# Two dense graph layers with residual norms and hyperbolic tangent maps

A Trainium2 kernel in raw Bass, and a series of changes to it. Each change is traced through the code, then its result is given.

The sync engine streams pairs of 128-row adjacency tiles, 1024 columns wide, into a ring of buffers. In layer 0 the tensor engine multiplies them with the node features in `xA` into `Y`, panel by panel for 8 panels of 32 pairs, while the vector engine sums degrees in `dsum`. After each panel the vector, scalar and tensor engines form the residual, its norm, the tangent vectors in `xtA` and the row and column scores, with `E` and `yb` reused from step to step. Layer 1 works in units of one tile: the scalar engine takes sigmoids of the scores, the vector and Pool engines multiply them with loaded tiles, and the tensor engine accumulates in `outp`. Counting semaphores order every handover, and in layer 1 `slot_free` guards the reuse of each PSUM slot.

## The inputs

The reference program's inputs, by name, type and shape:

~~~text
x: float32 [8192, 128]
adj: float32 [8192, 8192]
L0_gnn_t: float32 [1]
L0_gnn_alpha: float32 [1]
L0_gnn_W: float32 [128, 128]
L0_gnn_b: float32 [128]
L1_gnn_w_par: float32 [256]
L1_gnn_b_par: float32 [1]
L1_gnn_w_chi: float32 [256]
L1_gnn_b_chi: float32 [1]
~~~

## The kernel

This version passes the check below. Parts that the changes do not touch are left out, as marked.

~~~python
from contextlib import ExitStack
import concourse.bass as bass
from concourse import mybir
F32 = mybir.dt.float32
ALU = mybir.AluOpType
ACT = mybir.ActivationFunctionType
N = 8192
P = 128
D = 128
BP = 1024
NPAN = N // BP
TPP = BP // P
BANK = 512
GC = 512
GT = GC // P
NG = N // GC
TURNED = 0
LN_EPS = 1e-5
MIN_NORM = 1e-15
CLIP = 1.0 - 1e-7
MAXNORM = 1.0 - 1e-5
CH = 2 * BP
UPP = N // P
PPP = UPP // 2
PAIRS = NPAN * PPP
EARLY = 3
RING = 7
EXTRA = 3
CB = 3
KB = 3
SB = 3
PE_LAG = 2
# ... lines 33 to 35 left out
T_LOADX, T_SCALEX = 25, 29
T_UNITS = 22
T_OWN = 27
LATE_PE = {2: T_DEG, 6: T_LIN, 27: T_TURN, 31: T_PRP, 34: T_ROWS}
LATE_ACT = {14: T_STD, 17: T_X1, 19: T_SQ, 21: T_NRM, 24: T_LN, 27: T_XT, 32: T_XTT, 39: T_COPY}
LATE_DVE = {5: T_INV, 10: T_RES, 11: T_STATS, 14: T_RSTD, 21: T_LOGA, 24: T_FAC, 34: T_PRCR}
def early_groups():
    groups = []
    for a in range(NPAN - 1):
        for p in range(min(EARLY, a + 1)):
            groups.append((p, range(0 if p == a else a * TPP, (a + 1) * TPP), a))
    return groups
def plan():
    unit_at, units, ends, waiting = {}, [], [], []
    groups = early_groups()
    for k, (p, tiles, a) in enumerate(groups):
        for jt in tiles:
            waiting.append((k, p, jt, (a + 1) * PPP + (T_OWN if p == a else T_UNITS)))
    for g in range(PAIRS):
        if waiting and waiting[0][3] <= g:
            k, p, jt, _ = waiting.pop(0)
            unit_at[g] = len(units)
# ... lines 58 to 76 left out
UNIT_AT, UNIT, N_EARLY, GROUPS, ENDS = plan()
UNITS = len(UNIT)
GROUP_START = {0: 0} | {ENDS[k - 1] + 1: k for k in range(1, len(ENDS))}
LATE0 = N_EARLY
TURN = 4
BLOCK = [n for n in range(N_EARLY, UNITS) if UNIT[n][1] >= EARLY and UNIT[n][2] // TPP == UNIT[n][1]]
OWN = [n for i, n in enumerate(BLOCK) if i % TPP < TURN]
OWN_AT = {n: i for i, n in enumerate(OWN)}
BLOCK_AT = {n: i // TPP for i, n in enumerate(BLOCK)}
def is_first(n):
    return n in GROUP_START
def is_end(n):
    return ENDS[UNIT[n][0]] == n
def finals():
    out, base = [], {}
    for k, (p, tiles, a) in enumerate(GROUPS):
        if a == NPAN - 1:
            base[p] = ENDS[k] + 1
    for p in range(EARLY, NPAN):
        out.append((p, base[p]))
        if p - EARLY < EARLY:
            out.append((p - EARLY, base[p] + 34))
    return out
FINALS = finals()
FIN_OF = {p: k for k, (p, _) in enumerate(FINALS)}
F_EVAC, F_SQUARE, F_NORMS, F_NORMS_SLOT, F_ROOT, F_FLOOR, F_INV, F_RSTD, F_SHIFT, F_TANH, F_MAPPED, F_INV2, F_SCALES, \
    F_NORM, F_TURN, F_SLOT, F_ADD, F_STATS, F_AGGR = 3, 4, 4, 6, 7, 8, 9, 9, 11, 12, 13, 14, 16, 14, 16, 18, 19, 20, 28
F_EPS = 30
F_STORE = 36
L_ROOT, L_RSTD, L_SHIFT, L_NORM = 34, 36, 37, 40
F_STEPS = 9
def f_steps(k, i):
    return k * F_STEPS + i
SLOT_TWO, SLOT_THREE = LATE0, LATE0 + 41
# ... lines 111 to 133 left out
SLOT_OF_UNIT, SLOT_OF_NORMS, SLOT_OF_FINAL = slot_plan()
ROWS_GONE = max(k for k, (p, _, a) in enumerate(GROUPS) if p == 2 and a < NPAN - 1)
# ... lines 136 to 160 left out
LOADS = load_plan()
LOAD_OF = {(kind, j): (e, c) for kind, j, e, _, c in LOADS}
# ... lines 163 to 178 left out
ROWS_OF = row_plan()
def rows_of(n):
    k, p, _ = UNIT[n]
    return ROWS_OF[(p, "early")] if GROUPS[k][2] < NPAN - 1 else ROWS_OF[k]
# ... lines 183 to 196 left out
EVAC_AT_PAIR, EVAC_AT_UNIT = evac_plan()
ADDED = [sum(p < EARLY and p < a < NPAN - 1 for p, _, a in GROUPS[:k]) for k in range(len(GROUPS))]
ADDED_ALL = ADDED[-1]
ROW_LOAD_AT = {}
# ... lines 201 to 203 left out
MORE = LATE0 + 16
def buffer_of(n, few):
    if n < MORE:
        return n % few, n - few if n >= few else None
    k = (n - MORE) % (few + 1)
    return (few, n - few - 1 if n > MORE else None) if k == 0 else ((MORE + k - 1) % few, n - few - 1)
APART = {n for n in range(MORE + 8, UNITS) if n % 8 == 2 and n not in OWN_AT}
SUMS = [n + 1 - sum(m in APART for m in range(n + 1)) for n in range(UNITS)]
LAST_OF_EARLY = {ENDS[k]: k for k, (p, _, a) in enumerate(GROUPS) if p < EARLY and a == NPAN - 1}
GROUP_OF_FINAL = [max(k for k, (q, _, _) in enumerate(GROUPS) if q == p) for p, _ in FINALS]
def adj_resnorm_kernel(nc, x_g, xT, g_blk, a_blk, WT, b_row, alpha, w_par, b_par, w_chi, b_chi, out):
    with ExitStack() as ctx:
        def sb(name, shape):
            return ctx.enter_context(nc.sbuf_tensor(name, shape, F32))
        def sem(name):
            return ctx.enter_context(nc.semaphore(name))
        ring = sb("ring", [P, RING * CH])
        xA = sb("xA", [P, N])
        xtA = sb("xtA", [P, N])
        acc = sb("acc", [P, EARLY * BP])
        scores = sb("scores", [P, 3, 2, BP])
        chi_few = sb("chi", [P, CB, BP])
        keys_few = sb("keys", [P, KB, BP])
        dsum = sb("dsum", [P, 2 * BP])
        yb = sb("yb", [P, BP])
        taken = sb("taken", [P, BP])
        res = sb("res", [P, BP])
        xTt = yb
        rows = xTt[0:2, :]
        prcr = sb("prcr", [P, UPP * 2])
        ones = sb("ones", [P, 1])
        ident = sb("ident", [P, P])
        WTs = sb("WTs", [P, D])
        wl = sb("wl", [P, 2])
        wr = sb("wr", [P, 2])
        bpc = sb("bpc", [P, 2])
        bpc2 = sb("bpc2", [P, 2 * TPP])
        bb = sb("bb", [P, D])
        alph = sb("alph", [P, 1])
        oma = sb("oma", [P, 1])
        epsc = sb("epsc", [P, 1])
        mv = sb("mv", [P, TPP, 2])
        bst = sb("bst", [P, TPP, 6])
        small = sb("small", [P, 20, TPP])
        (std, rstd, ss, nrm, nrm2, clp, om, rom, tt2, uu, lnu, um1, zz, ums, l1p,
         dg, sf, rc, inv, mb) = [small[:, k, :] for k in range(20)]
# ... lines 250 to 256 left out
        def entry(e):
            if e == RING + EXTRA:
                return scores[:, 2, :, :].rearrange("p k c -> p (k c)")
            return ring[:, e * CH:(e + 1) * CH] if e < RING else xA[:, (e - RING) * CH:(e - RING + 1) * CH]
        def chi(n):
            b, _ = buffer_of(n, CB)
            return chi_few[:, b, :] if b < CB else xA[:, EXTRA * CH:EXTRA * CH + BP]
        def keys(n):
            return keys_few[:, n % KB, :]
        own_par = [taken[:, :], xA[:, EXTRA * CH + BP:EXTRA * CH + 2 * BP]]
        def natural_of_own(n, k):
            return loaded("nat", (BLOCK[BLOCK_AT[n] * TPP] + k) // 2), k % 2
        def loaded(kind, j):
            e, c = LOAD_OF[(kind, j)]
            return entry(e), r_in[e], 16 * c
        def columns(t, k):
            at = k // 2 * 2 * P + k % 2
            return t[:, at:at + 2 * P - 1:2]
        def half(t, n):
            return t[:, (n % 2) * BP:(n % 2 + 1) * BP]
        ps = [ctx.enter_context(nc.psum_tensor(f"ps{k}", [P, CH], F32)) for k in range(2)]
        slots = [ps[0][:, 0:BP], ps[0][:, BP:CH], ps[1][:, 0:BP]]
        Y, E = slots[0], slots[1]
        outp = ps[1][:, BP:CH]
        plcl_d = nc.dram_tensor("plcl_d", [2, N], F32)
        const_in = sem("const_in")
        ident_ready = sem("ident_ready")
        oma_ready = sem("oma_ready")
        bpc2_ready = sem("bpc2_ready")
        x_in = [sem(f"x_in{G}") for G in range(NG)]
        r_in = [sem(f"r_in{e}") for e in range(RING + EXTRA + 1)]
        l_in = [sem(f"l_in{k}") for k in range(3)]
        l0_used = sem("l0_used")
        deg_added = sem("deg_added")
        folded = sem("folded")
        deg_ready = sem("deg_ready")
        dve_step = sem("dve_step")
        inv_ready = sem("inv_ready")
        xT_in = sem("xT_in")
        xTs_scaled = sem("xTs_scaled")
        y_evac = sem("y_evac")
        h_ready = sem("h_ready")
        res_ready = sem("res_ready")
# ... lines 300 to 306 left out
        ln_ready = sem("ln_ready")
        fac_ready = sem("fac_ready")
        xt_ready = sem("xt_ready")
        xTp_ready = sem("xTp_ready")
        xTt_ready = sem("xTt_ready")
        prp_ready = sem("prp_ready")
        prcr_ready = sem("prcr_ready")
        rowp_ready = sem("rowp_ready")
        rows_ready = sem("rows_ready")
        rows_out = sem("rows_out")
        c_ready = sem("c_ready")
        p_ready = sem("p_ready")
        own_turned = sem("own_turned")
# ... lines 320 to 343 left out
        N_CONST = 9
        def slot_free(eng, before):
            kind, i = before
            if kind == "unit" and i in APART:
                eng.wait_ge(m1_ready, i + 1)
            elif kind == "unit":
                eng.wait_ge(k_ready, SUMS[i])
            elif kind == "norms":
                eng.wait_ge(f_norm, i + 1)
            elif kind == "final":
                eng.wait_ge(v_ready, i + 1)
            elif kind == "layer 0":
                eng.wait_ge(y_evac, NPAN)
            else:
                eng.wait_ge(rows_ready, NPAN)
                eng.wait_ge(prcr_ready, NPAN)
        block = ctx.enter_context(nc.Block())
        @block.sync
        def _(sp):
            def wait_free(e, before):
                if before is None:
                    if e == RING + EXTRA:
                        sp.wait_ge(c_ready, ENDS[ROWS_GONE] + 1)
                        sp.wait_ge(p_ready, ENDS[ROWS_GONE] + 1)
                    elif e >= RING:
                        sp.wait_ge(l0_used, PAIRS)
                    return
                kind, j = before
                if kind == "pair":
                    sp.wait_ge(l0_used, j + 1)
                    sp.wait_ge(deg_added, j + 2 if j % PPP == 0 else j + 1)
                elif kind == "trn":
                    sp.wait_ge(m1_ready, 2 * j + 2)
                else:
                    sp.wait_ge(m2_ready, 2 * j + 2)
                    if 2 * j in BLOCK_AT:
                        sp.wait_ge(own_turned, (BLOCK_AT[2 * j] + 1) * TURN)
            def store(k):
                p, _ = FINALS[k]
                sp.wait_ge(o_ready, k + 1)
                sp.dma_start(out[p * BP:(p + 1) * BP, :].rearrange("(c p t) d -> p c (t d)", p=P, t=2),
                             x1f[k % 2][:, :].rearrange("p (c e) -> p c e", e=2 * D)).then_inc(out_done, 16)
            for kind, j, e, before, _ in LOADS:
# ... lines 387 to 389 left out
                else:
                    n = 2 * j
                    _, p, jt = UNIT[n]
                    at = jt % TPP * P
                    src = (g_blk if kind == "trn" else a_blk)[jt // TPP, p, at:at + 2 * P, :]
                    if kind == "nat":
                        for k, (_, b) in enumerate(FINALS):
                            if n == b + F_STORE and k > 0:
                                store(k - 1)
                if kind == "pair" and j in (2, 4):
                    sp.wait_ge(x_in[j // 2 - 1], 64)
                wait_free(e, before)
                sp.dma_start(entry(e), src.rearrange("(p t) c -> p (t c)", t=2)).then_inc(r_in[e], 16)
            store(NPAN - 2)
            half_panel = TPP // 2 * P
            for h, there, count in ((0, o_ready, NPAN), (1, o_half, 1)):
                at = (NPAN - 1) * BP + h * half_panel
                sp.wait_ge(there, count)
                sp.dma_start(out[at:at + half_panel, :].rearrange("(c p t) d -> p c (t d)", p=P, t=2),
                             x1f[(NPAN - 1) % 2][:, h * half_panel:(h + 1) * half_panel]
                             .rearrange("p (c e) -> p c e", e=2 * D)).then_inc(out_done, 16)
            sp.wait_ge(out_done, 16 * (NPAN + 1))
        @block.gpsimd
        def _(pool):
            pool.memset(ones[:, :], 1.0).then_inc(ident_ready, 1)
            pool.memset(epsc[:, :], LN_EPS).then_inc(ident_ready, 1)
            pool.memset(ident[:, :], 0.0).then_inc(ident_ready, 1)
            pool.wait_ge(ident_ready, 3)
            pool.affine_select(out=ident[:, :], in_=ident[:, :], compare_op=ALU.not_equal, fill=1.0, base=0,
                               pattern=[[-1, P]], channel_multiplier=1).then_inc(ident_ready, 1)
            def fold(r):
                pool.wait_ge(deg_added, (r + 1) * PPP)
                pool.tensor_tensor(out=dsum[:, 0:BP], in0=dsum[:, 0:BP], in1=dsum[:, BP:2 * BP],
                                   op=ALU.add).then_inc(folded, 1)
            def second_product(n):
                t, here, count = loaded("nat", n // 2)
                pool.wait_ge(here, count)
                pool.wait_ge(c_ready, n + 1)
                pool.tensor_tensor(out=chi(n), in0=chi(n), in1=half(t, n),
                                   op=ALU.mult).then_inc(m2_ready, 1)
            def add_taken(k):
                p, _, a = GROUPS[k]
                if a == p:
                    return
                at = acc[:, p * BP:(p + 1) * BP]
                pool.wait_ge(out_evac, k + 1)
                pool.tensor_tensor(out=at, in0=taken[:, :], in1=at, op=ALU.add).then_inc(acc_added, 1)
            def norm_floor(k):
                at = slice(k * TPP, (k + 1) * TPP)
                pool.wait_ge(f_norm, k + 1)
                pool.tensor_scalar(s_nm[:, at], s_n[:, at], MIN_NORM, None, ALU.max).then_inc(f_step, 1)
            def mapped_norm(k):
                at = slice(k * TPP, (k + 1) * TPP)
                pool.wait_ge(f_step, f_steps(k, 2))
                pool.wait_ge(f_tanh, k + 1)
                pool.tensor_tensor(out=s_s1[:, at], in0=s_th[:, at], in1=s_rn[:, at], op=ALU.mult).then_inc(f_step, 1)
                pool.wait_ge(f_step, f_steps(k, 3))
                pool.tensor_tensor(out=s_n2[:, at], in0=s_s1[:, at], in1=s_n[:, at], op=ALU.mult).then_inc(f_step, 1)
                pool.wait_ge(f_step, f_steps(k, 4))
                pool.tensor_scalar(s_n2[:, at], s_n2[:, at], MIN_NORM, None, ALU.max).then_inc(f_step, 1)
                pool.tensor_tensor(out=s_s1[:, at], in0=s_s1[:, at], in1=factors(k), op=ALU.mult).then_inc(f_step, 1)
            def factors(k):
                p, _ = FINALS[k]
                return s_fac[:, p * TPP:(p + 1) * TPP]
            def epsilon(k):
                at = slice(k * TPP, (k + 1) * TPP)
                pool.tensor_tensor(out=s_e[:, at], in0=factors(k), in1=factors(k), op=ALU.mult).then_inc(e_ready, 1)
                pool.wait_ge(e_ready, 2 * k + 1)
                pool.tensor_scalar(s_e[:, at], s_e[:, at], LN_EPS, None, ALU.mult).then_inc(e_ready, 1)
            def add_epsilon(k):
                at = slice(k * TPP, (k + 1) * TPP)
                pool.wait_ge(e_ready, 2 * k + 2)
                pool.wait_ge(fvar_ready, k + 1)
                pool.tensor_tensor(out=s_e[:, at], in0=mvf[:, at, 1], in1=s_e[:, at], op=ALU.add).then_inc(ve_ready, 1)
            def scales(k):
                at = slice(k * TPP, (k + 1) * TPP)
                pool.wait_ge(f_step, f_steps(k, 7))
                pool.tensor_scalar(s_s[:, at], s_s[:, at], MAXNORM, 1.0, ALU.mult, ALU.min).then_inc(f_step, 1)
                pool.wait_ge(f_step, f_steps(k, 8))
                pool.tensor_tensor(out=s_s[:, at], in0=s_s1[:, at], in1=s_s[:, at], op=ALU.mult).then_inc(f_step, 1)
            def shift(k):
                at = slice(k * TPP, (k + 1) * TPP)
                pool.wait_ge(rs_ready, k + 1)
                pool.tensor_tensor(out=s_mb[:, at], in0=mvf[:, at, 0], in1=s_rs[:, at], op=ALU.mult).then_inc(mb_raw, 1)
                pool.wait_ge(mb_raw, k + 1)
                pool.tensor_scalar(s_mb[:, at], s_mb[:, at], -1.0, None, ALU.mult).then_inc(bias_ready, 1)
            def final(k, i):
                if i == F_FLOOR:
# ... lines 478 to 513 left out
        def _(act):
            def load_xT(r):
                if r > 0:
                    act.wait_ge(h_ready, r)
                    act.wait_ge(prp_ready, r)
                    act.wait_ge(rowp_ready, r)
                    act.wait_ge(rows_out, 16 * r)
                act.dma_start(yb[:, :], xT[:, r * BP:(r + 1) * BP]).then_inc(xT_in, 16)
            def scale_xT(r):
                act.wait_ge(xT_in, 16 * (r + 1))
                act.wait_ge(oma_ready, 1)
                act.activation(yb[:, :], yb[:, :], ACT.Copy, scale=oma[:, 0:1]).then_inc(xTs_scaled, 1)
            def deviation(r):
                act.wait_ge(var_ready, r + 1)
                act.activation(std, mv[:, :, 1], ACT.Sqrt, bias=epsc[:, 0:1]).then_inc(std_ready, 1)
            def normalise(r):
                act.wait_ge(mb_ready, r + 1)
                for k in range(TPP):
                    ins = act.activation(res[:, k * D:(k + 1) * D], res[:, k * D:(k + 1) * D], ACT.Identity,
                                         bias=mb[:, k:k + 1], scale=rstd[:, k:k + 1])
                ins.then_inc(x1_ready, 1)
                act.wait_ge(x1_ready, r + 1)
            def squares(r):
                act.wait_ge(h_ready, r + 1)
                for k in range(TPP):
                    ins = act.activation(xTt[:, k * D:(k + 1) * D], res[:, k * D:(k + 1) * D], ACT.Square,
                                         accum_out=ss[:, k:k + 1])
                ins.then_inc(ss_ready, 1)
            def norms(r):
                act.wait_ge(ss_ready, r + 1)
                act.activation(nrm, ss, ACT.Sqrt).then_inc(nrm_ready, 1)
            def logarithm(r):
                act.wait_ge(u_ready, r + 1)
                act.activation(lnu, uu, ACT.Ln).then_inc(ln_ready, 1)
            def tangent(r):
                act.wait_ge(fac_ready, r + 1)
                for k in range(TPP):
                    at = r * BP + k * D
                    ins = act.activation(xtA[:, at:at + D], res[:, k * D:(k + 1) * D], ACT.Copy, scale=s_fac[:, r * TPP + k:r * TPP + k + 1])
                ins.then_inc(xt_ready, 1)
            def copy_turned_tangent(r):
                act.wait_ge(xTp_ready, r + 1)
                act.wait_ge(ss_ready, r + 1)
                act.activation(xTt[:, :], E, ACT.Copy).then_inc(xTt_ready, 1)
            def copy_rows(r):
                act.wait_ge(rowp_ready, r + 1)
                act.activation(rows.rearrange("a (c p t) -> a c t p", p=P, t=2),
                               E[0:2, :].rearrange("a (c t p) -> a c t p", p=P, t=2), ACT.Copy).then_inc(rows_ready, 1)
                act.wait_ge(rows_ready, r + 1)
                act.dma_start(plcl_d[:, r * BP:(r + 1) * BP], rows).then_inc(rows_out, 16)
            def load_rows(p, b):
                act.wait_ge(rows_out, 16 * (p + 1))
                for k in range(2):
                    act.dma_start(scores[:, b, k, :], plcl_d[k:k + 1, p * BP:(p + 1) * BP].to_broadcast([P, BP])) \
                        .then_inc(l_in[b], 16)
            def passage(r, tick):
                if tick == T_LOADX and r + 1 < NPAN:
                    load_xT(r + 1)
                if tick == T_SCALEX and r + 1 < NPAN:
                    scale_xT(r + 1)
                if tick == T_STD:
                    deviation(r)
                if tick == T_X1:
                    normalise(r)
                if tick == T_SQ:
                    squares(r)
                if tick == T_NRM:
                    norms(r)
                if tick == T_LN:
                    logarithm(r)
                if tick == T_XT:
                    tangent(r)
                if tick == T_XTT:
                    copy_turned_tangent(r)
                if tick == T_COPY:
                    copy_rows(r)
                if tick == T_LOADL and r < EARLY:
                    load_rows(r, r)
            def sigmoids(n):
# ... lines 593 to 601 left out
                elif b == CB:
                    act.wait_ge(l0_used, PAIRS)
                    act.wait_ge(res_ready, NPAN)
                act.activation(chi(n), scores[:, row, 1, :], ACT.Sigmoid,
                               bias=prcr[:, 2 * jt + 1:2 * jt + 2]).then_inc(c_ready, 1)
                if n in OWN_AT:
                    i = OWN_AT[n]
                    if i >= 2:
                        act.wait_ge(m1_ready, OWN[i - 2] + 1)
                    elif i == 1:
                        act.wait_ge(l0_used, PAIRS)
                        act.wait_ge(res_ready, NPAN)
                    else:
# ... lines 615 to 621 left out
                act.activation(dst, scores[:, row, 0, :], ACT.Sigmoid,
                               bias=prcr[:, 2 * jt:2 * jt + 1]).then_inc(p_ready, 1)
            def next_rows(k):
                b, _, e = ROWS_OF[k]
                act.wait_ge(c_ready, e + 1)
                act.wait_ge(p_ready, e + 1)
                load_rows(GROUPS[k][0], b)
            def take_out(k):
                p, _, a = GROUPS[k]
                act.wait_ge(kt_used, ENDS[k] + 1)
                if a == p:
                    act.activation(acc[:, p * BP:(p + 1) * BP], outp, ACT.Copy).then_inc(out_evac, 1)
                else:
                    act.wait_ge(acc_added, ADDED[k])
                    act.activation(taken[:, :], outp, ACT.Copy).then_inc(out_evac, 1)
            def evacuate(k):
                _, b = FINALS[k]
                act.wait_ge(kt_used, b)
                act.wait_ge(uT_ready, k)
                act.activation(uT, outp, ACT.Copy).then_inc(out_evac, 1)
            def evacuate_early_panel(k):
                p, _, _ = GROUPS[k]
                act.wait_ge(kt_used, ENDS[k] + 1)
                act.activation(acc[:, p * BP:(p + 1) * BP], outp, ACT.Copy).then_inc(out_evac, 1)
            def square(k):
                p, _ = FINALS[k]
                act.wait_ge(out_evac, GROUP_OF_FINAL[k] + 1)
                act.wait_ge(norms_ready, k)
                act.activation(sqT, uT if p >= EARLY else acc[:, p * BP:(p + 1) * BP], ACT.Square).then_inc(sq_ready, 1)
            def norm(k):
                at = slice(k * TPP, (k + 1) * TPP)
                act.wait_ge(norms_ready, k + 1)
                act.activation(s_n[:, at], slots[SLOT_OF_NORMS[k][0]][:, 0:TPP], ACT.Sqrt).then_inc(f_norm, 1)
            def final_deviation(k):
                at = slice(k * TPP, (k + 1) * TPP)
                act.wait_ge(ve_ready, k + 1)
                act.activation(s_sd[:, at], s_e[:, at], ACT.Sqrt).then_inc(f_dev, 1)
            def tanh(k):
                at = slice(k * TPP, (k + 1) * TPP)
                act.wait_ge(f_step, f_steps(k, 1))
                act.activation(s_th[:, at], s_nm[:, at], ACT.Tanh).then_inc(f_tanh, 1)
            def final_normalise(k, i):
                if i == 0:
                    act.wait_ge(bias_ready, k + 1)
                t = x1f[k % 2][:, i * D:(i + 1) * D]
                j = k * TPP + i
                ins = act.activation(t, t, ACT.Identity, bias=s_mb[:, j:j + 1], scale=s_rs[:, j:j + 1])
                if i == (TPP - 1 if k < NPAN - 1 else TPP // 2 - 1):
                    ins.then_inc(o_ready, 1)
# ... lines 671 to 688 left out
            def load_nodes(G):
                src = x_g[G].rearrange("(a t) (c s d) -> s a c t d", t=2, s=2, d=D)
                for c in range(2):
                    for h in range(2):
                        at = G * GC + c * 2 * D
                        act.dma_start(xA[h * P // 2:(h + 1) * P // 2, at:at + 2 * D]
                                      .rearrange("a (t d) -> a t d", t=2), src[h, :, c]).then_inc(x_in[G], 16)
            load_nodes(0)
            load_nodes(1)
            for dst, src in (
                (alph[:, :], alpha.rearrange("(a d) -> a d", a=1).to_broadcast([P, 1])),
                (WTs[:, :], WT), (bb[:, :], b_row.rearrange("(a d) -> a d", a=1).to_broadcast([P, D])),
                (bpc[:, 0:1], b_par.rearrange("(a d) -> a d", a=1).to_broadcast([P, 1])),
                (bpc[:, 1:2], b_chi.rearrange("(a d) -> a d", a=1).to_broadcast([P, 1])),
                (wl[:, 0:1], w_par[0:D].rearrange("(d a) -> d a", a=1)),
                (wl[:, 1:2], w_chi[0:D].rearrange("(d a) -> d a", a=1)),
                (wr[:, 0:1], w_par[D:2 * D].rearrange("(d a) -> d a", a=1)),
                (wr[:, 1:2], w_chi[D:2 * D].rearrange("(d a) -> d a", a=1)),
            ):
                act.dma_start(dst, src).then_inc(const_in, 16)
            act.wait_ge(ident_ready, 4)
            for G in range(2, NG):
                load_nodes(G)
            load_xT(0)
# ... lines 713 to 746 left out
        def _(dve):
            steps = [0]
            def step(ins):
                steps[0] += 1
                ins.then_inc(dve_step, 1)
                dve.wait_ge(dve_step, steps[0])
            def degree_sums(g):
                r, q = divmod(g, PPP)
                t, here, count = loaded("pair", g)
                dve.wait_ge(here, count)
                if q == 0:
                    return
                if q == 1:
                    t0, here, count = loaded("pair", g - 1)
                    dve.wait_ge(here, count)
                    dve.wait_ge(deg_ready, r)
                    for h in range(2):
                        dve.tensor_tensor(out=half(dsum, h), in0=half(t0, h), in1=half(t, h), op=ALU.add) \
                            .then_inc(deg_added, 1)
                    return
                dve.wait_ge(deg_added, g)
                dve.tensor_tensor(out=dsum[:, :], in0=dsum[:, :], in1=t, op=ALU.add).then_inc(deg_added, 1)
            def evacuate_y(r):
                dve.wait_ge(l0_used, (r + 1) * PPP)
                dve.wait_ge(xTs_scaled, r + 1)
                dve.scalar_tensor_tensor(out=yb[:, :], in0=Y, scalar=alph[:, 0:1], in1=yb[:, :],
                                         op0=ALU.mult, op1=ALU.add).then_inc(y_evac, 1)
            def inverse_degrees(r):
                dve.wait_ge(deg_ready, r + 1)
                step(dve.tensor_scalar(dg, E[:, 0:TPP], alph[:, 0:1], oma[:, 0:1], ALU.mult, ALU.add))
                step(dve.scalar_tensor_tensor(out=sf, in0=dg, scalar=0.0, in1=dg, op0=ALU.is_equal, op1=ALU.add))
                step(dve.reciprocal(rc, sf))
                dve.scalar_tensor_tensor(out=inv, in0=dg, scalar=0.0, in1=rc, op0=ALU.not_equal, op1=ALU.mult) \
                    .then_inc(inv_ready, 1)
            def residual(r):
                dve.wait_ge(h_ready, r + 1)
                dve.wait_ge(inv_ready, r + 1)
                dve.wait_ge(xt_ready, r)
                for k in range(TPP):
                    ins = dve.scalar_tensor_tensor(out=res[:, k * D:(k + 1) * D], in0=E[:, k * D:(k + 1) * D],
                                                   scalar=inv[:, k:k + 1], in1=bb[:, :], op0=ALU.mult, op1=ALU.add)
                step(ins)
                dve.scalar_tensor_tensor(out=res[:, :], in0=res[:, :], scalar=0.0, in1=xA[:, r * BP:(r + 1) * BP],
                                         op0=ALU.max, op1=ALU.add).then_inc(res_ready, 1)
            def statistics(r):
                dve.wait_ge(res_ready, r + 1)
                for k in range(TPP):
                    ins = dve.bn_stats(bst[:, k, :], res[:, k * D:(k + 1) * D])
                step(ins)
                for k in range(TPP):
                    ins = dve.bn_aggr(mv[:, k, :], bst[:, k, :])
                ins.then_inc(var_ready, 1)
            def inverse_deviation(r):
                dve.wait_ge(std_ready, r + 1)
                step(dve.reciprocal(rstd, std))
                dve.scalar_tensor_tensor(out=mb, in0=mv[:, :, 0], scalar=-1.0, in1=rstd,
                                         op0=ALU.mult, op1=ALU.mult).then_inc(mb_ready, 1)
            def log_map_argument(r):
                dve.wait_ge(nrm_ready, r + 1)
                step(dve.tensor_scalar(nrm2, nrm, MIN_NORM, None, ALU.max))
                step(dve.tensor_scalar(clp, nrm2, CLIP, None, ALU.min))
                step(dve.tensor_scalar(om, clp, -1.0, 1.0, ALU.mult, ALU.add))
                step(dve.reciprocal(rom, om))
                step(dve.scalar_tensor_tensor(out=tt2, in0=clp, scalar=2.0, in1=rom, op0=ALU.mult, op1=ALU.mult))
                dve.tensor_scalar(uu, tt2, 1.0, None, ALU.add).then_inc(u_ready, 1)
            def log_map_factor(r):
                dve.wait_ge(ln_ready, r + 1)
                step(dve.tensor_scalar(um1, uu, -1.0, None, ALU.add))
                step(dve.tensor_scalar(zz, um1, 0.0, None, ALU.is_equal))
                step(dve.tensor_tensor(out=ums, in0=um1, in1=zz, op=ALU.add))
                step(dve.reciprocal(um1, ums))
                step(dve.tensor_tensor(out=ums, in0=lnu, in1=um1, op=ALU.mult))
                step(dve.tensor_tensor(out=ums, in0=ums, in1=zz, op=ALU.add))
                step(dve.scalar_tensor_tensor(out=l1p, in0=ums, scalar=0.5, in1=tt2, op0=ALU.mult, op1=ALU.mult))
                step(dve.reciprocal(um1, nrm2))
                dve.tensor_tensor(out=s_fac[:, r * TPP:(r + 1) * TPP], in0=l1p, in1=um1, op=ALU.mult).then_inc(fac_ready, 1)
            def row_biases(r):
                dve.wait_ge(prp_ready, r + 1)
                dve.tensor_tensor(out=prcr[:, r * 2 * TPP:(r + 1) * 2 * TPP], in0=E[:, 0:2 * TPP], in1=bpc2[:, :],
                                  op=ALU.add).then_inc(prcr_ready, 1)
            def passage(r, tick):
                if tick == T_INV:
                    inverse_degrees(r)
                if tick == T_RES:
                    residual(r)
                if tick == T_STATS:
                    statistics(r)
                if tick == T_RSTD:
                    inverse_deviation(r)
                if tick == T_LOGA:
                    log_map_argument(r)
                if tick == T_FAC:
                    log_map_factor(r)
                if tick == T_PRCR:
                    row_biases(r)
            def first_product(n):
# ... lines 843 to 846 left out
                else:
                    t, here, count = loaded("trn", n // 2)
                    dve.wait_ge(here, count)
                    other = half(t, n)
                dve.wait_ge(p_ready, n + 1)
                if n in APART:
                    dve.wait_ge(kt_used, n - KB + 1)
                dve.tensor_tensor(out=keys(n) if n in APART else s, in0=s, in1=other, op=ALU.mult).then_inc(m1_ready, 1)
            def key(n):
                if n in APART:
                    return
                dve.wait_ge(m1_ready, n + 1)
                dve.wait_ge(m2_ready, n + 1)
                if n >= KB:
                    dve.wait_ge(kt_used, n - KB + 1)
                dve.tensor_tensor(out=keys(n), in0=slots[SLOT_OF_UNIT[n][0]], in1=chi(n),
                                  op=ALU.add).then_inc(k_ready, 1)
            def norm_inverse(k, i):
                at = slice(k * TPP, (k + 1) * TPP)
                dve.wait_ge(f_step, f_steps(k, i))
                if i == 1:
                    dve.reciprocal(s_rn[:, at], s_nm[:, at]).then_inc(f_step, 1)
                else:
                    dve.reciprocal(s_s[:, at], s_n2[:, at]).then_inc(f_step, 1)
            def add_residual(k):
                dve.wait_ge(f_step, f_steps(k, F_STEPS))
                dve.wait_ge(uT_ready, k + 1)
                if k >= 2:
                    dve.wait_ge(out_done, 16 * (k - 1))
                else:
                    dve.wait_ge(xt_ready, NPAN)
                    dve.wait_ge(rowp_ready, NPAN)
                    dve.wait_ge(rows_out, 16 * NPAN)
                p, _ = FINALS[k]
                for i in range(TPP):
                    t, j, at = x1f[k % 2][:, i * D:(i + 1) * D], k * TPP + i, p * BP + i * D
                    ins = dve.scalar_tensor_tensor(out=t, in0=slots[SLOT_OF_FINAL[k][0]][:, i * D:(i + 1) * D],
                                                   scalar=s_s[:, j:j + 1], in1=xtA[:, at:at + D],
                                                   op0=ALU.mult, op1=ALU.add)
                ins.then_inc(v_ready, 1)
            def final_statistics(k, i):
                if i == 0:
                    dve.wait_ge(v_ready, k + 1)
                    dve.wait_ge(fvar_ready, k)
                ins = dve.bn_stats(bstf[:, i, :], x1f[k % 2][:, i * D:(i + 1) * D])
                if i == TPP - 1:
                    ins.then_inc(st_ready, 1)
            def variances(k):
                dve.wait_ge(st_ready, k + 1)
                for i in range(TPP):
                    ins = dve.bn_aggr(mvf[:, k * TPP + i, :], bstf[:, i, :])
                ins.then_inc(fvar_ready, 1)
            def final_inverse(k):
                at = slice(k * TPP, (k + 1) * TPP)
                dve.wait_ge(f_dev, k + 1)
                dve.reciprocal(s_rs[:, at], s_sd[:, at]).then_inc(rs_ready, 1)
# ... lines 903 to 918 left out
            def constants():
                dve.wait_ge(const_in, 16 * N_CONST)
                dve.tensor_scalar(oma[:, :], alph[:, :], -1.0, 1.0, ALU.mult, ALU.add).then_inc(oma_ready, 1)
                dve.wait_ge(oma_ready, 1)
                for k in range(TPP):
                    dve.tensor_copy(bpc2[:, 2 * k:2 * k + 2], bpc[:, :]).then_inc(bpc2_ready, 1)
                dve.wait_ge(bpc2_ready, TPP)
            for g in range(PAIRS):
# ... lines 927 to 956 left out
            for i in range(TPP // 2, TPP):
                t, j = x1f[k % 2][:, i * D:(i + 1) * D], k * TPP + i
                ins = dve.tensor_scalar(t, t, s_rs[:, j:j + 1], s_mb[:, j:j + 1], ALU.mult, ALU.add)
            ins.then_inc(o_half, 1)
        @block.tensor
        def _(pe):
            def pair(g):
                r, q = divmod(g, PPP)
                t, here, count = loaded("pair", g)
                pe.wait_ge(here, count)
                if r == 0:
                    pe.wait_ge(x_in[q // 2], 64)
                if q == 0:
                    pe.wait_ge(y_evac, r)
                for tt in range(2):
                    tile = 2 * q + tt
                    for h in range(BP // BANK):
                        ins = pe.matmul(Y[:, h * BANK:(h + 1) * BANK], xA[:, tile * D:(tile + 1) * D],
                                        t[:, tt * BP + h * BANK:tt * BP + (h + 1) * BANK],
                                        start=(tile == 0), stop=(tile == UPP - 1))
                ins.then_inc(l0_used, 1)
            def degrees(r):
                pe.wait_ge(folded, r + 1)
                pe.wait_ge(rows_ready, r)
                for k in range(TPP):
                    ins = pe.matmul(E[:, k:k + 1], columns(dsum, k), ones[:, 0:1], start=True, stop=True)
                ins.then_inc(deg_ready, 1)
            def linear(r):
                pe.wait_ge(y_evac, r + 1)
                pe.wait_ge(inv_ready, r + 1)
                for k in range(TPP):
                    ins = pe.matmul(E[:, k * D:(k + 1) * D], columns(yb, k), WTs[:, :], start=True, stop=True)
                ins.then_inc(h_ready, 1)
            def turn_tangent(r):
                pe.wait_ge(xt_ready, r + 1)
                pe.wait_ge(res_ready, r + 1)
                for k in range(TPP):
                    at = r * BP + k * D
                    ins = pe.transpose(E[:, k * P:(k + 1) * P], xtA[:, at:at + D], ident[:, :])
                ins.then_inc(xTp_ready, 1)
            def column_scores(r):
                pe.wait_ge(xTt_ready, r + 1)
                for k in range(TPP):
                    ins = pe.matmul(E[:, 2 * k:2 * k + 2], xTt[:, k * P:(k + 1) * P], wr[:, :], start=True, stop=True)
                ins.then_inc(prp_ready, 1)
            def row_scores(r):
                pe.wait_ge(prcr_ready, r + 1)
                for h in range(BP // BANK):
                    ins = pe.matmul(E[0:2, h * BANK:(h + 1) * BANK], wl[:, :], xTt[:, h * BANK:(h + 1) * BANK],
                                    start=True, stop=True)
                ins.then_inc(rowp_ready, 1)
            def passage(r, tick):
                if tick == T_DEG:
                    degrees(r)
                if tick == T_LIN:
                    linear(r)
                if tick == T_TURN:
                    turn_tangent(r)
                if tick == T_PRP:
                    column_scores(r)
                if tick == T_ROWS:
                    row_scores(r)
# ... lines 1019 to 1045 left out
            def turn_own(n):
                s, before = SLOT_OF_UNIT[n]
                slot_free(pe, before)
                for k in range(TPP):
                    (t, here, count), h = natural_of_own(n, k)
                    pe.wait_ge(here, count)
                    ins = pe.transpose(columns(slots[s], k), columns(half(t, h), UNIT[n][2] % TPP), ident[:, :])
                ins.then_inc(own_turned, 1)
            def norms(k):
                pe.wait_ge(sq_ready, k + 1)
                s, before = SLOT_OF_NORMS[k]
                slot_free(pe, before)
                for j in range(TPP):
                    ins = pe.matmul(slots[s][:, j:j + 1], columns(sqT, j), ones[:, 0:1], start=True, stop=True)
                ins.then_inc(norms_ready, 1)
            def turn(k):
                p, b = FINALS[k]
                pe.wait_ge(out_evac, GROUP_OF_FINAL[k] + 1)
                s, before = SLOT_OF_FINAL[k]
                slot_free(pe, before)
                src = uT if p >= EARLY else acc[:, p * BP:(p + 1) * BP]
                for j in range(TPP):
                    ins = pe.transpose(slots[s][:, j * D:(j + 1) * D], columns(src, j), ident[:, :])
                ins.then_inc(uT_ready, 1)
# ... lines 1070 to 1094 left out
def kernel(x, adj, L0_gnn_t, L0_gnn_alpha, L0_gnn_W, L0_gnn_b, L1_gnn_w_par, L1_gnn_b_par, L1_gnn_w_chi, L1_gnn_b_chi):
# ... lines 1096 to 1112 left out
    args = [nc.dram_tensor(k, v.shape, mybir.dt.from_np(v.dtype), kind="ExternalInput").ap() for k, v in arrays.items()]
    out = nc.dram_tensor("out_0", (N, D), F32, kind="ExternalOutput").ap()
# ... lines 1115 to 1118 left out
~~~

## The check

Each version is built for the chip and then run in the instruction-level simulator with its race detector on. The run must end, and the outputs must be finite and agree with the reference within bounds. A version can fail by a data race (a PSUM bank conflict among them), a semaphore race, a deadlock, NaN or inf, wrong values, a read of memory that it has not written, or a refusal by the build. The simulator fills memory that was never written with NaN and refuses most reads of bytes that still belong to an earlier tile.

## Change 1, to the kernel above

~~~diff
--- before.py
+++ after.py
@@ -310,6 +310,7 @@
         xTp_ready = sem("xTp_ready")
         xTt_ready = sem("xTt_ready")
         prp_ready = sem("prp_ready")
+        scored_ready = sem("scored_ready")
         prcr_ready = sem("prcr_ready")
         rowp_ready = sem("rowp_ready")
         rows_ready = sem("rows_ready")
@@ -353,7 +354,7 @@
             elif kind == "final":
                 eng.wait_ge(v_ready, i + 1)
             elif kind == "layer 0":
-                eng.wait_ge(y_evac, NPAN)
+                eng.wait_ge(y_evac, 2 * NPAN)
             else:
                 eng.wait_ge(rows_ready, NPAN)
                 eng.wait_ge(prcr_ready, NPAN)
~~~

The change declares a semaphore scored_ready and makes the "layer 0" branch of slot_free wait for y_evac to reach 2 * NPAN in place of NPAN. Two things are to be checked: whether the increments of y_evac in evacuate_y add up to the count that slot_free awaits, and whether scored_ready can be declared with no instruction that signals or awaits it.

`evacuate_y(r)` signals `y_evac` with one instruction, `.then_inc(y_evac, 1)`, behind `dve.wait_ge(l0_used, (r + 1) * PPP)`. `pair` adds 1 to `l0_used` for each of 256 pairs, so r runs over 8 panels and `y_evac` ends at 8. `pair` and `linear` count alike, with `r` and `r + 1`. The "layer 0" branch now asks for 2 * 8 = 16, which is 8 more than is ever added. `scored_ready` is only declared; no instruction carries it, so it blocks nothing.

`Y` is `slots[0]`, and the branch guards its first reuse after layer 0. For a unit outside `OWN_AT` and `APART`, the scalar engine's sigmoid that signals `p_ready` writes into the slot that `key` later reads as `slots[SLOT_OF_UNIT[n][0]]`. At the first unit that follows layer 0 in that slot it waits for 16 with the count at 8.

`first_product` then waits for `p_ready`, `second_product` for the next `c_ready`, and `wait_free` for `m1_ready` and `m2_ready`. None of these engines has another `evacuate_y` to run, so nothing moves again.

Verdict: it deadlocks.

Result: the version deadlocked.

~~~text
DeadlockException: Deadlock detected!
simulate(): machine quiescent with 9 timeline(s) still parked — deadlock:
  Core 0: ACT is stuck at I-5046 (Activation, kernel.py:623): y_evac (Sem142) is 8 and must be >= 16. Everything found on this core that adds to it has run; DVE I-9841 (TensorScalarPtr, kernel.py:773) is the last in program order.
  Core 0: DVE is stuck at I-9848 (TensorTensor, kernel.py:855): p_ready (Sem164) is 154 and must be >= 155. ACT I-5046 (Activation, kernel.py:623) would add 1, but ACT is stuck at it; 357 more instructions would add to it.
  Core 0: PE is stuck at I-14857 (EventSemaphore, just before kernel.py:1038): out_evac (Sem170) is 15 and must be >= 16. ACT I-5049 (Activation, kernel.py:637) would add 1, but comes 2 instructions after I-5046, where ACT is stuck; 10 more instructions would add to it.
[cut]
~~~

## Change 2, to the kernel above

~~~diff
--- before.py
+++ after.py
@@ -754,15 +754,13 @@
                 r, q = divmod(g, PPP)
                 t, here, count = loaded("pair", g)
                 dve.wait_ge(here, count)
-                if q == 0:
-                    return
-                if q == 1:
-                    t0, here, count = loaded("pair", g - 1)
-                    dve.wait_ge(here, count)
-                    dve.wait_ge(deg_ready, r)
-                    for h in range(2):
-                        dve.tensor_tensor(out=half(dsum, h), in0=half(t0, h), in1=half(t, h), op=ALU.add) \
-                            .then_inc(deg_added, 1)
+                if q < 2:
+                    if q == 0:
+                        dve.wait_ge(folded, r)
+                    else:
+                        dve.wait_ge(deg_ready, r)
+                    dve.tensor_tensor(out=half(dsum, 1 - q), in0=half(t, 0), in1=half(t, 1), op=ALU.add) \
+                        .then_inc(deg_added, 1)
                     return
                 dve.wait_ge(deg_added, g)
                 dve.tensor_tensor(out=dsum[:, :], in0=dsum[:, :], in1=t, op=ALU.add).then_inc(deg_added, 1)
~~~

The change makes degree_sums add the two halves of each panel's first two pairs separately, into half(dsum, 1) and half(dsum, 0), with one deg_added increment per pair. Two things are to be checked: whether the waits on folded and deg_ready keep each half of dsum until its last reader has finished, and whether every wait on deg_added still matches the work counted.

At q = 0 the add writes `half(dsum, 1)` after `dve.wait_ge(folded, r)`. `fold(r - 1)` reads both halves and brings `folded` to r. `degrees` reads `columns(dsum, k)`, whose last slice, k = 7, starts at 769 and stops at 1024, so it stays in half 0 and `fold` is the last reader of half 1. At q = 1 the add writes `half(dsum, 0)` after `dve.wait_ge(deg_ready, r)`, and `degrees(r - 1)`, the last reader of half 0, brings `deg_ready` to r. For r = 0 both waits are for 0, and both halves are written before any read.

Each pair now adds 1 to `deg_added`: 1 + 1 + 30 = 32 per panel, the (r + 1) * PPP that `fold` awaits. Before pair g exactly g increments are issued, so `dve.wait_ge(deg_added, g)` covers every earlier add. In `wait_free`, j + 1 therefore covers pair j, and j + 2 for a panel's first pair covers it with one pair to spare. Every tile enters the sum once.

Verdict: it passes the check.

Result: the version passed the check.

## Change 3, to the kernel above

~~~diff
--- before.py
+++ after.py
@@ -371,7 +371,7 @@
                 kind, j = before
                 if kind == "pair":
                     sp.wait_ge(l0_used, j + 1)
-                    sp.wait_ge(deg_added, j + 2 if j % PPP == 0 else j + 1)
+                    sp.wait_ge(deg_added, j + 1)
                 elif kind == "trn":
                     sp.wait_ge(m1_ready, 2 * j + 2)
                 else:
@@ -397,7 +397,7 @@
                             if n == b + F_STORE and k > 0:
                                 store(k - 1)
                 if kind == "pair" and j in (2, 4):
-                    sp.wait_ge(x_in[j // 2 - 1], 64)
+                    sp.wait_ge(x_in[j // 2 - 1], 32 if j == 2 else 64)
                 wait_free(e, before)
                 sp.dma_start(entry(e), src.rearrange("(p t) c -> p (t c)", t=2)).then_inc(r_in[e], 16)
             store(NPAN - 2)
~~~

The change makes wait_free await deg_added at j + 1 for every earlier pair, and lowers the x_in[0] count awaited before the load of pair 2 from 64 to 32. Two things are to be checked: whether deg_added at j + 1 implies that degree_sums has finished reading both halves of pair j, and whether no access relies on the sync engine's x_in[0] wait for all four loads.

In `degree_sums` a panel's first pair returns at `if q == 0:` without a signal. The second pair issues two adds, each with `.then_inc(deg_added, 1)`: h = 0 reads `half(t0, 0)` and h = 1 reads `half(t0, 1)`. For j = 0, `deg_added` at 1 covers only h = 0, so the load that reuses pair 0's entry may overwrite `half(t0, 1)` under its reader. That is a real fault, but the sync engine meets the `x_in` wait first, at pair 2 and ahead of that load's own `wait_free`.

`load_nodes(0)` issues four DMAs on `x_in[0]`, 16 each, with no wait between them, 64 in all. The Trainium skill ("DMA: Bandwidth & Descriptors") states that engines post their increments separately, so a partial count names no bytes. Thus 32 can be met by any two of the four loads.

This wait alone would not harm a chip: it only paces the sync engine, and `pair` itself awaits `x_in[q // 2]` at 64 before reading `xA`. The check still refuses a count that different loads can satisfy: a semaphore race.

Verdict: it fails with a semaphore race.

Result: the version failed with a semaphore race.

~~~text
SemaphoreRace: SP (I-55) waits for semaphore $104 x_in0 >= 32, which can be met by Activation (I-3644) (incremented it to 16), Activation (I-3645) (incremented it to 32) and also by Activation (I-3646) (incremented it to 48), Activation (I-3647) (incremented it to 64): on hardware the wait may pass after either.
~~~

## Change 4, on top of change 2

~~~diff
--- before.py
+++ after.py
@@ -229,13 +229,13 @@
         taken = sb("taken", [P, BP])
         res = sb("res", [P, BP])
         xTt = yb
-        rows = xTt[0:2, :]
+        rows = xTt[0:TPP, 0:2 * P]
         prcr = sb("prcr", [P, UPP * 2])
         ones = sb("ones", [P, 1])
         ident = sb("ident", [P, P])
         WTs = sb("WTs", [P, D])
-        wl = sb("wl", [P, 2])
-        wr = sb("wr", [P, 2])
+        w4 = sb("w4", [P, 4])
+        scored = sb("scored", [P, 2 * TPP])
         bpc = sb("bpc", [P, 2])
         bpc2 = sb("bpc2", [P, 2 * TPP])
         bb = sb("bb", [P, D])
@@ -310,6 +310,7 @@
         xTp_ready = sem("xTp_ready")
         xTt_ready = sem("xTt_ready")
         prp_ready = sem("prp_ready")
+        scored_ready = sem("scored_ready")
         prcr_ready = sem("prcr_ready")
         rowp_ready = sem("rowp_ready")
         rows_ready = sem("rows_ready")
@@ -371,7 +372,7 @@
                 kind, j = before
                 if kind == "pair":
                     sp.wait_ge(l0_used, j + 1)
-                    sp.wait_ge(deg_added, j + 2 if j % PPP == 0 else j + 1)
+                    sp.wait_ge(deg_added, j + 1)
                 elif kind == "trn":
                     sp.wait_ge(m1_ready, 2 * j + 2)
                 else:
@@ -517,7 +518,7 @@
                     act.wait_ge(h_ready, r)
                     act.wait_ge(prp_ready, r)
                     act.wait_ge(rowp_ready, r)
-                    act.wait_ge(rows_out, 16 * r)
+                    act.wait_ge(rows_out, 32 * r)
                 act.dma_start(yb[:, :], xT[:, r * BP:(r + 1) * BP]).then_inc(xT_in, 16)
             def scale_xT(r):
                 act.wait_ge(xT_in, 16 * (r + 1))
@@ -557,12 +558,14 @@
                 act.activation(xTt[:, :], E, ACT.Copy).then_inc(xTt_ready, 1)
             def copy_rows(r):
                 act.wait_ge(rowp_ready, r + 1)
-                act.activation(rows.rearrange("a (c p t) -> a c t p", p=P, t=2),
-                               E[0:2, :].rearrange("a (c t p) -> a c t p", p=P, t=2), ACT.Copy).then_inc(rows_ready, 1)
+                act.activation(rows.rearrange("a (p t) -> a t p", t=2),
+                               E[0:TPP, 0:2 * P].rearrange("a (t p) -> a t p", t=2), ACT.Copy).then_inc(rows_ready, 1)
                 act.wait_ge(rows_ready, r + 1)
-                act.dma_start(plcl_d[:, r * BP:(r + 1) * BP], rows).then_inc(rows_out, 16)
+                for k in range(2):
+                    act.dma_start(plcl_d[k, r * BP:(r + 1) * BP].rearrange("(c e) -> c e", e=2 * P),
+                                  rows[k * TPP // 2:(k + 1) * TPP // 2, :]).then_inc(rows_out, 16)
             def load_rows(p, b):
-                act.wait_ge(rows_out, 16 * (p + 1))
+                act.wait_ge(rows_out, 32 * (p + 1))
                 for k in range(2):
                     act.dma_start(scores[:, b, k, :], plcl_d[k:k + 1, p * BP:(p + 1) * BP].to_broadcast([P, BP])) \
                         .then_inc(l_in[b], 16)
@@ -700,10 +703,10 @@
                 (WTs[:, :], WT), (bb[:, :], b_row.rearrange("(a d) -> a d", a=1).to_broadcast([P, D])),
                 (bpc[:, 0:1], b_par.rearrange("(a d) -> a d", a=1).to_broadcast([P, 1])),
                 (bpc[:, 1:2], b_chi.rearrange("(a d) -> a d", a=1).to_broadcast([P, 1])),
-                (wl[:, 0:1], w_par[0:D].rearrange("(d a) -> d a", a=1)),
-                (wl[:, 1:2], w_chi[0:D].rearrange("(d a) -> d a", a=1)),
-                (wr[:, 0:1], w_par[D:2 * D].rearrange("(d a) -> d a", a=1)),
-                (wr[:, 1:2], w_chi[D:2 * D].rearrange("(d a) -> d a", a=1)),
+                (w4[:, 0:1], w_par[0:D].rearrange("(d a) -> d a", a=1)),
+                (w4[:, 1:2], w_chi[0:D].rearrange("(d a) -> d a", a=1)),
+                (w4[:, 2:3], w_par[D:2 * D].rearrange("(d a) -> d a", a=1)),
+                (w4[:, 3:4], w_chi[D:2 * D].rearrange("(d a) -> d a", a=1)),
             ):
                 act.dma_start(dst, src).then_inc(const_in, 16)
             act.wait_ge(ident_ready, 4)
@@ -820,8 +823,12 @@
                 dve.tensor_tensor(out=s_fac[:, r * TPP:(r + 1) * TPP], in0=l1p, in1=um1, op=ALU.mult).then_inc(fac_ready, 1)
             def row_biases(r):
                 dve.wait_ge(prp_ready, r + 1)
-                dve.tensor_tensor(out=prcr[:, r * 2 * TPP:(r + 1) * 2 * TPP], in0=E[:, 0:2 * TPP], in1=bpc2[:, :],
+                dve.wait_ge(rowp_ready, r)
+                four = E[:, 0:4 * TPP].rearrange("p (k s) -> p k s", s=4)
+                dve.tensor_tensor(out=prcr[:, r * 2 * TPP:(r + 1) * 2 * TPP].rearrange("p (k s) -> p k s", s=2),
+                                  in0=four[:, :, 2:4], in1=bpc2.rearrange("p (k s) -> p k s", s=2),
                                   op=ALU.add).then_inc(prcr_ready, 1)
+                dve.tensor_copy(scored.rearrange("p (s k) -> p k s", s=2), four[:, :, 0:2]).then_inc(scored_ready, 1)
             def passage(r, tick):
                 if tick == T_INV:
                     inverse_degrees(r)
@@ -874,7 +881,7 @@
                 else:
                     dve.wait_ge(xt_ready, NPAN)
                     dve.wait_ge(rowp_ready, NPAN)
-                    dve.wait_ge(rows_out, 16 * NPAN)
+                    dve.wait_ge(rows_out, 32 * NPAN)
                 p, _ = FINALS[k]
                 for i in range(TPP):
                     t, j, at = x1f[k % 2][:, i * D:(i + 1) * D], k * TPP + i, p * BP + i * D
@@ -995,13 +1002,13 @@
             def column_scores(r):
                 pe.wait_ge(xTt_ready, r + 1)
                 for k in range(TPP):
-                    ins = pe.matmul(E[:, 2 * k:2 * k + 2], xTt[:, k * P:(k + 1) * P], wr[:, :], start=True, stop=True)
+                    ins = pe.matmul(E[:, 4 * k:4 * k + 4], xTt[:, k * P:(k + 1) * P], w4[:, :], start=True, stop=True)
                 ins.then_inc(prp_ready, 1)
             def row_scores(r):
+                pe.wait_ge(scored_ready, r + 1)
                 pe.wait_ge(prcr_ready, r + 1)
-                for h in range(BP // BANK):
-                    ins = pe.matmul(E[0:2, h * BANK:(h + 1) * BANK], wl[:, :], xTt[:, h * BANK:(h + 1) * BANK],
-                                    start=True, stop=True)
+                for t in range(2):
+                    ins = pe.transpose(E[0:TPP, t * P:(t + 1) * P], scored[:, t:2 * TPP:2], ident[:, :])
                 ins.then_inc(rowp_ready, 1)
             def passage(r, tick):
                 if tick == T_DEG:
~~~

The change computes row and column scores in one matmul with w4, transposes the row scores from scored, stores rows by two DMAs, and shortens a deg_added wait. Two things are to be checked: whether the order through scored, E, rows and plcl_d gives each node its own score, and whether scored_ready, prcr_ready, rowp_ready and rows_out order every reuse of scored, E and xTt.

`column_scores` writes `E[:, 4 * k:4 * k + 4]` for tile k: row scores first, column scores last. `four[:, :, 2:4]` goes to column 2k + s of the panel's part of `prcr`, and `scored` takes row score s at column 8s + k. The transposes read columns t, t + 2, and so on, so row 4s + c of `E` holds tile 2c + t at 128t + p. `copy_rows` moves it to 2p + t, and DMA k stores rows 4k to 4k + 3: node 256c + 2p + t lands at its own offset.

`row_biases(r)` awaits `rowp_ready` at r, after the previous transposes of `scored`. `row_scores(r)` awaits `scored_ready` and `prcr_ready` at r + 1, so both reads of `E` precede its overwrite; `degrees` awaits `rows_ready`. TensorE completes in program order, says the Trainium skill ("TensorE: Matmul & The Clock Gate"), so `rowp_ready` also means `column_scores` has left `xTt`. Two DMAs give 32 per panel, as the `rows_out` waits now ask. `deg_added` rises once per pair, so j + 1 covers pair j.

Verdict: it passes the check.

Result: the version passed the check.

## Change 5, on top of change 4

~~~diff
--- before.py
+++ after.py
@@ -283,10 +283,12 @@
         ident_ready = sem("ident_ready")
         oma_ready = sem("oma_ready")
         bpc2_ready = sem("bpc2_ready")
+        x_first = sem("x_first")
         x_in = [sem(f"x_in{G}") for G in range(NG)]
         r_in = [sem(f"r_in{e}") for e in range(RING + EXTRA + 1)]
         l_in = [sem(f"l_in{k}") for k in range(3)]
         l0_used = sem("l0_used")
+        y_first = sem("y_first")
         deg_added = sem("deg_added")
         folded = sem("folded")
         deg_ready = sem("deg_ready")
@@ -354,7 +356,7 @@
             elif kind == "final":
                 eng.wait_ge(v_ready, i + 1)
             elif kind == "layer 0":
-                eng.wait_ge(y_evac, NPAN)
+                eng.wait_ge(y_evac, 2 * NPAN)
             else:
                 eng.wait_ge(rows_ready, NPAN)
                 eng.wait_ge(prcr_ready, NPAN)
@@ -372,7 +374,7 @@
                 kind, j = before
                 if kind == "pair":
                     sp.wait_ge(l0_used, j + 1)
-                    sp.wait_ge(deg_added, j + 1)
+                    sp.wait_ge(deg_added, j + 2 if j % PPP == 0 else j + 1)
                 elif kind == "trn":
                     sp.wait_ge(m1_ready, 2 * j + 2)
                 else:
@@ -695,7 +697,7 @@
                     for h in range(2):
                         at = G * GC + c * 2 * D
                         act.dma_start(xA[h * P // 2:(h + 1) * P // 2, at:at + 2 * D]
-                                      .rearrange("a (t d) -> a t d", t=2), src[h, :, c]).then_inc(x_in[G], 16)
+                                      .rearrange("a (t d) -> a t d", t=2), src[h, :, c]).then_inc(x_first if G == c == 0 else x_in[G], 16)
             load_nodes(0)
             load_nodes(1)
             for dst, src in (
@@ -768,10 +770,14 @@
                 dve.wait_ge(deg_added, g)
                 dve.tensor_tensor(out=dsum[:, :], in0=dsum[:, :], in1=t, op=ALU.add).then_inc(deg_added, 1)
             def evacuate_y(r):
-                dve.wait_ge(l0_used, (r + 1) * PPP)
+                dve.wait_ge(y_first, r + 1)
                 dve.wait_ge(xTs_scaled, r + 1)
-                dve.scalar_tensor_tensor(out=yb[:, :], in0=Y, scalar=alph[:, 0:1], in1=yb[:, :],
-                                         op0=ALU.mult, op1=ALU.add).then_inc(y_evac, 1)
+                for h in range(BP // BANK):
+                    if h == 1:
+                        dve.wait_ge(l0_used, (r + 1) * PPP)
+                    at = slice(h * BANK, (h + 1) * BANK)
+                    dve.scalar_tensor_tensor(out=yb[:, at], in0=Y[:, at], scalar=alph[:, 0:1], in1=yb[:, at],
+                                             op0=ALU.mult, op1=ALU.add).then_inc(y_evac, 1)
             def inverse_degrees(r):
                 dve.wait_ge(deg_ready, r + 1)
                 step(dve.tensor_scalar(dg, E[:, 0:TPP], alph[:, 0:1], oma[:, 0:1], ALU.mult, ALU.add))
@@ -969,16 +975,22 @@
                 r, q = divmod(g, PPP)
                 t, here, count = loaded("pair", g)
                 pe.wait_ge(here, count)
-                if r == 0:
+                if g == 0:
+                    pe.wait_ge(x_first, 32)
+                elif g == 1:
+                    pe.wait_ge(x_in[0], 32)
+                elif r == 0:
                     pe.wait_ge(x_in[q // 2], 64)
-                if q == 0:
-                    pe.wait_ge(y_evac, r)
-                for tt in range(2):
+                order = [(h, tt) for tt in range(2) for h in range(BP // BANK)]
+                for h, tt in sorted(order) if q in (0, PPP - 1) else order:
                     tile = 2 * q + tt
-                    for h in range(BP // BANK):
-                        ins = pe.matmul(Y[:, h * BANK:(h + 1) * BANK], xA[:, tile * D:(tile + 1) * D],
-                                        t[:, tt * BP + h * BANK:tt * BP + (h + 1) * BANK],
-                                        start=(tile == 0), stop=(tile == UPP - 1))
+                    if r > 0 and q == 0 and tt == 0:
+                        pe.wait_ge(y_evac, 2 * r - 1 + h)
+                    ins = pe.matmul(Y[:, h * BANK:(h + 1) * BANK], xA[:, tile * D:(tile + 1) * D],
+                                    t[:, tt * BP + h * BANK:tt * BP + (h + 1) * BANK],
+                                    start=(tile == 0), stop=(tile == UPP - 1))
+                    if q == PPP - 1 and (h, tt) == (0, 1):
+                        ins.then_inc(y_first, 1)
                 ins.then_inc(l0_used, 1)
             def degrees(r):
                 pe.wait_ge(folded, r + 1)
@@ -987,7 +999,7 @@
                     ins = pe.matmul(E[:, k:k + 1], columns(dsum, k), ones[:, 0:1], start=True, stop=True)
                 ins.then_inc(deg_ready, 1)
             def linear(r):
-                pe.wait_ge(y_evac, r + 1)
+                pe.wait_ge(y_evac, 2 * (r + 1))
                 pe.wait_ge(inv_ready, r + 1)
                 for k in range(TPP):
                     ins = pe.matmul(E[:, k * D:(k + 1) * D], columns(yb, k), WTs[:, :], start=True, stop=True)
~~~

The change evacuates Y in two halves using y_first and doubled y_evac counts, signals the first node loads on x_first, and awaits deg_added at j + 2 for each panel's first pair. Two things are to be checked: whether x_first and x_in[0] reach every count awaited in pair and the sync block, and whether y_first and y_evac order each half of Y between pair and evacuate_y.

`load_nodes(0)` issues four DMAs of 16. `x_first if G == c == 0 else x_in[G]` puts the two with c = 0 on `x_first` and the two with c = 1 on `x_in[0]`, so each ends at 32. In `pair`, g = 0 awaits `x_first` at 32 and g = 1 awaits `x_in[0]` at 32, and both are met. The sync block still has `sp.wait_ge(x_in[j // 2 - 1], 64)`; for j = 2 that is `x_in[0]` at 64, which 32 never reaches.

For `Y`, at q = 31 the sorted order finishes half 0 before `y_first`, and `evacuate_y` adds 2 per panel. `pair` awaits 2r - 1 for half 0 and 2r for half 1, and `linear` awaits 2 * (r + 1); this order holds.

So the sync engine stops before the load of pair 2. The tensor engine, in `pair(2)`, and the vector engine, in `degree_sums(2)`, wait for that load. `l0_used` stays at 2 and `y_first` at 0. All loads that add to `x_in[0]` are already issued, so nothing frees the sync engine.

Verdict: it deadlocks.

Result: the version deadlocked.

~~~text
DeadlockException: Deadlock detected!
simulate(): machine quiescent with 15 timeline(s) still parked — deadlock:
  Core 0: SP is stuck at I-55 (DMACopy, kernel.py:405): x_in0 (Sem105) is 32 and must be >= 64. Everything found on this core that adds to it has run; ACT I-3647 (DMACopy, kernel.py:699) is the last in program order.
  Core 0: PL is stuck at I-1869 (Tens
~~~
